# A change to a kernel

A Trainium2 kernel in raw Bass. Each change is traced through the code before it is run; then its result is given, and at the end why.

## The inputs

The reference program's inputs, by name, type and shape:

~~~text
x: float32 [4, 256, 128]
ctx_1024: float32 [4, 512, 128]
L0_xattn_sa_wq: float32 [128, 128]
L0_xattn_sa_wk: float32 [128, 128]
L0_xattn_sa_wv: float32 [128, 128]
L0_xattn_sa_wo: float32 [128, 128]
L0_xattn_ca_wq: float32 [128, 128]
L0_xattn_ca_wk: float32 [128, 128]
L0_xattn_ca_wv: float32 [128, 128]
L0_xattn_ca_wo: float32 [128, 128]
L0_xattn_g_sa: float32 [128]
L0_xattn_b_sa: float32 [128]
L0_xattn_g_qca: float32 [128]
L0_xattn_b_qca: float32 [128]
L0_xattn_g_kca: float32 [128]
L0_xattn_b_kca: float32 [128]
L0_xattn_g_vca: float32 [128]
L0_xattn_b_vca: float32 [128]
L0_xattn_g_out: float32 [128]
L0_xattn_b_out: float32 [128]
L0_xattn_ffn_w1: float32 [512, 128]
L0_xattn_ffn_b1: float32 [512]
L0_xattn_ffn_w2: float32 [128, 512]
L0_xattn_ffn_b2: float32 [128]
L1_xattn_sa_wq: float32 [128, 128]
L1_xattn_sa_wk: float32 [128, 128]
L1_xattn_sa_wv: float32 [128, 128]
L1_xattn_sa_wo: float32 [128, 128]
L1_xattn_samlp_wg: float32 [128, 512]
L1_xattn_samlp_wu: float32 [128, 512]
L1_xattn_samlp_wd: float32 [512, 128]
L1_xattn_ca_wq: float32 [128, 128]
L1_xattn_ca_wk: float32 [128, 128]
L1_xattn_ca_wv: float32 [128, 128]
L1_xattn_ca_wo: float32 [128, 128]
L1_xattn_camlp_wg: float32 [128, 512]
L1_xattn_camlp_wu: float32 [128, 512]
L1_xattn_camlp_wd: float32 [512, 128]
~~~

## The kernel

This version passes the check below. Parts that the changes do not touch are left out, as marked.

~~~python
import concourse.bass as bass
from concourse import mybir
from contextlib import ExitStack
B, TQ, TC, D = 4, 256, 512, 128
H0, DH0 = 16, 8
H1, DH1 = 2, 64
DF = 4 * D
EPS = 1e-5
P = 128
QT = TQ // P
GROUP = 4
GROUPS = H0 // GROUP
PAIRS = H0 // 2
PRODUCTS = 6
STACK = PRODUCTS * 2 * DH0
ROWS = STACK + 6
Q_PART = (0, 0, 0, 1, 1, 2)
K_PART = (0, 1, 2, 0, 1, 0)
SLAB_ORDER = (0, 1, 3, 2, 4, 5)
V_WIDTH = 32
T_KEYS = {"self": TQ, "cross": TC}
TILES = {u: GROUP * QT * T_KEYS[u] // 512 for u in T_KEYS}
WEIGHTS = (
# ... lines 24 to 34 left out
W_TILES = _n
W_FIRST = W_AT["self_wo"]
W_LAYER1 = W_AT["b_self_wq"]
VECTORS = ("g_in", "b_in", "g_k", "b_k", "g_v", "b_v", "g_mid", "b_mid", "g_out", "b_out", "b2", "b1")
V_AT = {n: i for i, n in enumerate(VECTORS)}
C_CENTRE, C_MEAN, C_IDENT, C_ONES, C_VEC = 0, P, 2 * P, 3 * P, 3 * P + 2
C_WIDTH = C_VEC + len(VECTORS) - 1 + DF // P
def attention_steps(u):
    return [("att", u, s, p) for s in range(-2, GROUPS + 1) for p in range(TILES[u])]
LAYER0 = (
    [("load",)]
    + [(k, n) for k in ("ln_centre", "ln_var", "ln_apply") for n in ("in", "ctx")]
    + [("q_proj", "self"), ("k_proj", "self"), ("v_proj", "self"), ("k_proj", "cross"), ("v_proj", "cross")]
    + attention_steps("self")
    + [("att_turn", "self"), ("att_norm", "self"), ("att_back", "self"), ("att_wo", "self")]
    + [("ln_centre", "mid"), ("ln_var", "mid"), ("ln_apply", "mid"), ("q_proj", "cross")]
    + attention_steps("cross")
    + [("att_turn", "cross"), ("att_norm", "cross"), ("att_back", "cross"), ("att_wo", "cross")]
    + [("ln_centre", "out"), ("ln_var", "out"), ("ln_apply", "out")]
    + [("ffn_up", 0), ("ffn_up", 1), ("ffn_down",)]
)
def layer1_half(u):
    n = QT * H1 * T_KEYS[u] // 512
    return (
        [("b_k", u), ("b_v", u), ("b_q", u)]
        + [("b_score", u, t) for t in range(n)]
        + [("b_norm", u, t) for t in range(n)]
        + [("b_turn", u, t) for t in range(n)]
        + [("b_pv", u), ("b_wo", u)]
        + [("b_mlp", u, 0), ("b_mlp", u, 1), ("b_down", u)]
    )
LAYER1 = [("b_load",)] + layer1_half("self") + layer1_half("cross") + [("b_store",)]
def weight(step):
    kind = step[0]
    if kind == "att":
        return 7
    if kind in ("load", "b_load", "b_store", "att_norm"):
        return 0
    if kind in ("b_mlp",):
        return 17
    if kind in ("b_down", "ffn_up", "ffn_down"):
        return 17
    if kind in ("b_score",):
        return 9
    return 8
def merged():
    total0, total1 = sum(map(weight, LAYER0)), sum(map(weight, LAYER1))
    out, n, done0, done1 = [], 0, 0, 0
    for step in LAYER0:
        while n < len(LAYER1) and done1 * total0 <= done0 * total1:
            out.append((1, LAYER1[n]))
            done1 += weight(LAYER1[n])
            n += 1
        out.append((0, step))
        done0 += weight(step)
    return out + [(1, s) for s in LAYER1[n:]]
MERGED = merged()
class Signal:
    def __init__(self, sem, per, first=0, own=None, credit=0):
        self.sem, self.per, self.first, self.own = sem, per, first, per if own is None else own
        self.credit = credit
    def at(self, i, k):
        return i * self.per + (self.credit + self.first + k)
    def before(self, i):
        return i * self.per + (self.credit + self.first + self.own - self.per)
def two_layers(nc, x_t, ctx_t, w_all, c_all, out_t):
    fp32, bf16, u32 = mybir.dt.float32, mybir.dt.bfloat16, mybir.dt.uint32
    ALU = mybir.AluOpType
    ACT = mybir.ActivationFunctionType
    AX = mybir.AxisListType.X
    ctx = ExitStack()
    with ctx:
        def sb(name, shape, dt=fp32):
            return ctx.enter_context(nc.sbuf_tensor(name, shape, dt))
        def signal(name, per):
            return Signal(ctx.enter_context(nc.semaphore(name)), per)
        def shared(name, credit=0, **own):
            sem, first, stages = ctx.enter_context(nc.semaphore(name)), 0, {}
            for stage, n in own.items():
                stages[stage] = Signal(sem, sum(own.values()), first, n, credit)
                first += n
            return stages
        W = sb("weights", [P, W_TILES, P])
        C = sb("constants", [P, C_WIDTH])
# ... lines 119 to 123 left out
        LN_N = {"in": TQ, "ctx": TC, "mid": TQ, "out": TQ}
# ... lines 125 to 164 left out
        ps = ctx.enter_context(nc.psum_tensor("ps", [P, 8, 512], fp32))
        neg_rows = ps[:, 5, :].bitcast(bf16)
        centre, mean, ident = C[:, C_CENTRE:C_CENTRE + P], C[:, C_MEAN:C_MEAN + P], C[:, C_IDENT:C_IDENT + P]
        def w(name, tile=0):
            return W[:, W_AT[name] + tile, :]
        def vec(name, col=0):
            at = C_VEC + V_AT[name] + col
            return C[:, at:at + 1]
        def by_norm(name, ctx_own=1):
            return {"ctx": signal(f"{name}_ctx", ctx_own), **shared(name, **{"in": 1, "mid": 1, "out": 1})}
        US = ("self", "cross")
        const_loaded = signal("const_loaded", 0)
        w_first_loaded = signal("w_first_loaded", 0)
        w_rest_loaded = signal("w_rest_loaded", 0)
        w_layer1_loaded = signal("w_layer1_loaded", 0)
        stacks_clear = signal("stacks_clear", 0)
        stacks_set = signal("stacks_set", 0)
        ones_set = signal("ones_set", 0)
# ... lines 183 to 188 left out
        squared = by_norm("squared")
        variance = by_norm("variance")
        logged = by_norm("logged")
        rooted = by_norm("rooted")
        scaled = by_norm("scaled")
        affine = by_norm("affine", 2)
        q_made = shared("q_made", self=1, cross=1)
        k_made = shared("k_made", self=1, cross=1)
        v_made = shared("v_made", self=1, cross=1)
        q_first = shared("q_first", self=1, cross=1)
        k_first = shared("k_first", self=1, cross=1)
        q_less = shared("q_less", self=1, cross=1)
        k_less = shared("k_less", self=1, cross=1)
        q_split = shared("q_split", self=2, cross=2)
        k_split = shared("k_split", self=2, cross=2)
        v_kept = shared("v_kept", self=1, cross=1)
        q_stacked = shared("q_stacked", self=16 * PRODUCTS, cross=16 * PRODUCTS)
        k_stacked = {u: signal(f"k_stacked_{u}", 32 * PRODUCTS) for u in US}
        scores = shared("scores", self=TILES["self"] * GROUPS, cross=TILES["cross"] * GROUPS)
        maxed = shared("maxed", self=TILES["self"] * GROUPS, cross=TILES["cross"] * GROUPS)
        neg_1 = shared("neg_1", self=GROUPS, cross=GROUPS)
        neg_2 = shared("neg_2", self=GROUPS, cross=GROUPS)
        neg_3 = shared("neg_3", self=GROUPS, cross=GROUPS)
# ... lines 212 to 216 left out
        weighted = shared("weighted", self=GROUPS, cross=GROUPS)
# ... lines 218 to 224 left out
        residual = shared("residual", self=1, cross=1)
# ... lines 226 to 228 left out
        layer0_done = signal("layer0_done", 1)
# ... lines 230 to 256 left out
        b_done = shared("b_done", credit=1, self=1, cross=1)
        stored = shared("stored", credit=16, store=16)["store"]
        LN_SRC = {"in": (x_in, x_loaded, 16), "ctx": (c_in, c_loaded, 16),
                  "mid": (attended["self"], residual["self"], 1), "out": (attended["cross"], residual["cross"], 1)}
        def ln_banks(n):
            if n == "ctx":
                return ps[:, 0, :], ps[:, 1, :]
            return ps[:, 5, 0:TQ], ps[:, 5, TQ:2 * TQ]
        Q_SRC = {"self": (normed["in"], affine["in"]), "cross": (normed["mid"], affine["mid"])}
        K_SRC = {"self": (normed["in"], affine["in"]), "cross": (k_in, affine["ctx"])}
        V_SRC = {"self": (normed["in"], affine["in"]), "cross": (v_in, affine["ctx"])}
        def q_bank(u):
            return ps[:, 2, 0:TQ]
        def k_bank(u):
            return ps[:, 3, 0:TQ] if u == "self" else ps[:, 0, :]
        def v_bank(u):
            return ps[:, 4, 0:TQ] if u == "self" else ps[:, 1, :]
        def b_k_bank(u):
            return ps[:, 6, 0:T_KEYS[u]]
        def b_v_bank(u):
            return ps[:, 7, 0:T_KEYS[u]].rearrange("p (t f) -> p t f", f=P)
        def b_q_bank(u):
            return ps[:, 6, TQ:2 * TQ] if u == "self" else ps[:, 6, 0:TQ]
        def b_tile(u, t):
            return [(t, qt) for qt in range(QT)] if u == "self" else [(t // QT, t % QT)]
        def b_score_bank(u, t, qt):
            return ps[:, 6 + t % 2, qt * TQ:(qt + 1) * TQ] if u == "self" else ps[:, 6 + t % 2, :]
        def reuse(eng, sig, i):
            if not (isinstance(i, int) and i == 0):
                eng.wait_ge(sig.sem, sig.before(i))
        def run(eng, steps):
            for kind, *args in LAYER0:
                if kind in steps:
                    steps[kind](0, *args)
            with eng.Fori(1, B) as b:
                for layer, (kind, *args) in MERGED:
                    if kind in steps:
                        steps[kind](b - 1 if layer else b, *args)
            for kind, *args in LAYER1:
                if kind in steps:
                    steps[kind](B - 1, *args)
        block = ctx.enter_context(nc.Block())
        @block.sync
        def _(sp):
            sp.dma_start(C[:, :], c_all).then_inc(const_loaded.sem, 16)
            sp.sem_inc(stored.sem, stored.credit)
            def load(i):
                reuse(sp, centred["in"], i)
                sp.dma_start(x_in[:, :], x_t[:, bass.ds(i * TQ, TQ)]).then_inc(x_loaded.sem, 16)
                reuse(sp, centred["ctx"], i)
                sp.dma_start(c_in[:, :], ctx_t[:, bass.ds(i * TC, TC)]).then_inc(c_loaded.sem, 16)
                if isinstance(i, int):
                    w_view = w_all.rearrange("p (t n) -> p t n", n=P)
                    sp.dma_start(W[:, 0:W_FIRST, :], w_view[:, 0:W_FIRST, :]).then_inc(w_first_loaded.sem, 16)
                    sp.dma_start(W[:, W_FIRST:W_LAYER1, :], w_view[:, W_FIRST:W_LAYER1, :]).then_inc(w_rest_loaded.sem, 16)
                    sp.dma_start(W[:, W_LAYER1:, :], w_view[:, W_LAYER1:, :]).then_inc(w_layer1_loaded.sem, 16)
                    sp.wait_ge(stacks_clear.sem, 2)
            def part_ready(first, split, i, part):
                if part == 0:
                    sp.wait_ge(first.sem, first.at(i, 1))
                else:
                    sp.wait_ge(split.sem, split.at(i, part))
            def q_proj(i, u):
                for n in SLAB_ORDER:
                    part_ready(q_first[u], q_split[u], i, Q_PART[n])
                    sp.dma_start(q_stack[u][16 * n:16 * n + 16, :, :], q_part[u][Q_PART[n]][:, :])\
                        .then_inc(q_stacked[u].sem, 16)
            def k_proj(i, u):
                for n in (0, 3, 5, 1, 4, 2):
                    part_ready(k_first[u], k_split[u], i, K_PART[n])
                    for hh in range(2):
                        at = 16 * n + DH0 * hh
                        sp.dma_start(k_stack[u][at:at + DH0, :, hh, :],
                                     k_part[u][K_PART[n]][64 * hh:64 * hh + 64, :]).then_inc(k_stacked[u].sem, 16)
            def b_load(i):
                reuse(sp, b_v_kept["cross"], i)
                sp.dma_start(ctx1[:, :], ctx_t[:, bass.ds(i * TC, TC)]).then_inc(ctx1_loaded.sem, 16)
            def b_store(i):
                sp.wait_ge(b_done["cross"].sem, b_done["cross"].at(i, 1))
                sp.dma_start(out_t[:, bass.ds(i * TQ, TQ)], b_out["cross"][:, :]).then_inc(stored.sem, 16)
            run(sp, dict(load=load, q_proj=q_proj, k_proj=k_proj, b_load=b_load, b_store=b_store))
            sp.wait_ge(stored.sem, stored.at(B - 1, 16))
        @block.gpsimd
        def _(pool):
            nc.gpsimd.memset(k_stack["cross"][:].rearrange("p a b t -> p (a b t)").bitcast(u32), 0)\
                .then_inc(stacks_clear.sem, 1)
            nc.gpsimd.memset(zeros[:, :, :], 0.0).then_inc(zeros_set.sem, 1)
            pool.wait_ge(zeros_set.sem, 1)
            def att(i, u, s, p):
                g = s + 1
                if p or not 0 <= g < GROUPS:
                    return
                slot = g % 2
                neg, rest, part = neg_max[:, slot], neg_rest[:, slot], neg_part[:, slot]
                pool.wait_ge(maxed[u].sem, maxed[u].at(i, TILES[u] * (g + 1)))
                if g >= 2:
                    pool.wait_ge(neg_turned[u].sem, neg_turned[u].at(i, g - 1))
                nc.gpsimd.tensor_tensor(part[:, :, :, 0], neg, zeros[:, :, :], ALU.add).then_inc(neg_1[u].sem, 1)
                pool.wait_ge(neg_1[u].sem, neg_1[u].at(i, g + 1))
                nc.gpsimd.tensor_tensor(rest, neg, part[:, :, :, 0], ALU.subtract).then_inc(neg_2[u].sem, 1)
                pool.wait_ge(neg_2[u].sem, neg_2[u].at(i, g + 1))
                nc.gpsimd.tensor_tensor(part[:, :, :, 1], rest, zeros[:, :, :], ALU.add).then_inc(neg_3[u].sem, 1)
                pool.wait_ge(neg_3[u].sem, neg_3[u].at(i, g + 1))
                nc.gpsimd.tensor_tensor(part[:, :, :, 2], rest, part[:, :, :, 1], ALU.subtract)\
                    .then_inc(neg_split[u].sem, 1)
            run(pool, dict(att=att))
        @block.scalar
        def _(act):
            nc.scalar.preload_act_table_set("natural_log_exp_and_others")
            act.wait_ge(const_loaded.sem, 16)
            act.wait_ge(eps_set.sem, 1)
            def ln_centre(i, n):
                act.wait_ge(centred[n].sem, centred[n].at(i, 1))
                nc.scalar.activation(square[n][:, :], ln_banks(n)[0], ACT.Square).then_inc(squared[n].sem, 1)
            def ln_var(i, n):
                act.wait_ge(variance[n].sem, variance[n].at(i, 1))
                nc.scalar.activation(logvar[n][:, :], ln_banks(n)[1], ACT.Ln, bias=eps[:, :]).then_inc(logged[n].sem, 1)
                act.wait_ge(logged[n].sem, logged[n].at(i, 1))
                nc.scalar.activation(rstd[n][:, :], logvar[n][:, :], ACT.Exp, scale=-0.5).then_inc(rooted[n].sem, 1)
            def q_proj(i, u):
                act.wait_ge(q_made[u].sem, q_made[u].at(i, 1))
                nc.scalar.copy(q_part[u][0][:, :], q_bank(u)).then_inc(q_first[u].sem, 1)
            def k_proj(i, u):
                act.wait_ge(k_made[u].sem, k_made[u].at(i, 1))
                nc.scalar.copy(k_part[u][0][:, :], k_bank(u)).then_inc(k_first[u].sem, 1)
            def v_proj(i, u):
                act.wait_ge(v_made[u].sem, v_made[u].at(i, 1))
                if isinstance(i, int):
                    act.wait_ge(stacks_set.sem, 2)
                nc.scalar.copy(v_ones[u][:, :, :, 0:DH0],
                               v_bank(u).rearrange("p (t h d) -> p t h d", h=H0, d=DH0)).then_inc(v_kept[u].sem, 1)
            def keep_heads(i, u, g):
                act.wait_ge(weighted[u].sem, weighted[u].at(i, g + 1))
                nc.scalar.copy(heads_t[:, g, :], ps[:, 4, 0:TQ]).then_inc(heads_kept[u].sem, 1)
            def att(i, u, s, p):
# ... lines 392 to 396 left out
                if p == 0 and s >= 2:
                    act.wait_ge(weighted[u].sem, weighted[u].at(i, s - 1))
                act.wait_ge(scores_t[u].sem, scores_t[u].at(i, n + 1))
                per_head = T_KEYS[u] // 256
                kt = 2 * (p % per_head)
# ... lines 402 to 404 left out
            def att_turn(i, u):
                keep_heads(i, u, GROUPS - 1)
            def att_back(i, u):
                act.wait_ge(heads_back[u].sem, heads_back[u].at(i, 1))
                nc.scalar.copy(heads_f[:, :], ps[:, 5, 0:TQ]).then_inc(heads_done[u].sem, 1)
            def ffn_up(i, m):
                act.wait_ge(ffn_made.sem, ffn_made.at(i, m + 1))
                for t in range(2):
                    nc.scalar.activation(hidden[:, 2 * m + t, :], ps[:, m, t * TQ:(t + 1) * TQ], ACT.Relu,
                                         bias=vec("b1", 2 * m + t)).then_inc(ffn_kept.sem, 1)
            def b_q(i, u):
                act.wait_ge(b_q_made[u].sem, b_q_made[u].at(i, 1))
                nc.scalar.mul(bq[:, :], b_q_bank(u), DH1 ** -0.5).then_inc(b_q_kept[u].sem, 1)
            def b_k(i, u):
                act.wait_ge(b_k_made[u].sem, b_k_made[u].at(i, 1))
                nc.scalar.copy(bk[:, 0:T_KEYS[u]], b_k_bank(u)).then_inc(b_k_kept[u].sem, 1)
            def b_score(i, u, t):
                act.wait_ge(b_maxed[u].sem, b_maxed[u].at(i, t + 1))
                for h, qt in b_tile(u, t):
                    nc.scalar.activation(b_probs[:, h, qt, 0:T_KEYS[u]], b_score_bank(u, t, qt), ACT.Exp,
                                         bias=b_neg[:, h, qt:qt + 1], accum_out=b_sum[:, h, qt:qt + 1])\
                        .then_inc(b_exped[u].sem, 1)
            def b_turn(i, u, m):
                act.wait_ge(b_turned[u].sem, b_turned[u].at(i, m + 1))
                per_head = T_KEYS[u] // 256
                kt = 2 * (m % per_head)
                nc.scalar.copy(b_probs_t[:, m // per_head, kt:kt + 2, :],
                               ps[:, 6 + m % 2, :].rearrange("p (t q) -> p t q", t=2)).then_inc(b_turned_kept[u].sem, 1)
            def b_pv(i, u):
                act.wait_ge(b_weighted[u].sem, b_weighted[u].at(i, 1))
                nc.scalar.copy(b_heads[:, :], ps[:, 6, 0:TQ]).then_inc(b_heads_kept[u].sem, 1)
            def b_mlp(i, u, m):
                act.wait_ge(b_gate_made[u].sem, b_gate_made[u].at(i, m + 1))
                nc.scalar.activation(b_exp[:, m, :], ps[:, 6, :], ACT.Exp, scale=-1.0).then_inc(b_gate_exp[u].sem, 1)
            run(act, dict(ln_centre=ln_centre, ln_var=ln_var, q_proj=q_proj, k_proj=k_proj, v_proj=v_proj,
# ... lines 440 to 442 left out
        def _(dve):
# ... lines 444 to 457 left out
            for u in US:
                for hh in range(2):
                    rows = k_stack[u][STACK:ROWS, :, hh, :]
                    nc.vector.tensor_scalar(rows, rows, C[STACK:ROWS, C_ONES + hh:C_ONES + hh + 1], None, ALU.add)\
                        .then_inc(ones_set.sem, 1)
            def ln_apply(i, n):
                dve.wait_ge(rooted[n].sem, rooted[n].at(i, 1))
                nc.vector.tensor_tensor(unit[n][:, :], ln_banks(n)[0], rstd[n][:, :], ALU.mult).then_inc(scaled[n].sem, 1)
                dve.wait_ge(scaled[n].sem, scaled[n].at(i, 1))
                outs = (("k", k_in), ("v", v_in)) if n == "ctx" else ((n, normed[n]),)
                for name, out in outs:
                    nc.vector.tensor_scalar(out[:, :], unit[n][:, :], vec(f"g_{name}"), vec(f"b_{name}"),
                                            ALU.mult, ALU.add).then_inc(affine[n].sem, 1)
            def split(i, bank, parts, rest, first, less, done):
                dve.wait_ge(first.sem, first.at(i, 1))
                nc.vector.tensor_tensor(rest[:, :], bank, parts[0][:, :], ALU.subtract).then_inc(less.sem, 1)
                dve.wait_ge(less.sem, less.at(i, 1))
                nc.vector.tensor_copy(parts[1][:, :], rest[:, :]).then_inc(done.sem, 1)
                dve.wait_ge(done.sem, done.at(i, 1))
                nc.vector.tensor_tensor(parts[2][:, :], rest[:, :], parts[1][:, :], ALU.subtract).then_inc(done.sem, 1)
            def q_proj(i, u):
                split(i, q_bank(u), q_part[u], q_rest[u], q_first[u], q_less[u], q_split[u])
            def k_proj(i, u):
                split(i, k_bank(u), k_part[u], k_rest[u], k_first[u], k_less[u], k_split[u])
            def place(i, u, g):
                dve.wait_ge(neg_turned[u].sem, neg_turned[u].at(i, g + 1))
                nc.vector.tensor_copy(q_stack[u][STACK:ROWS, 2 * g:2 * g + 2, :],
                                      neg_rows[STACK:ROWS, 0:2 * TQ].rearrange("p (a q) -> p a q", a=2))\
                    .then_inc(neg_placed[u].sem, 1)
            def att(i, u, s, p):
# ... lines 488 to 500 left out
                nc.vector.tensor_reduce(out, src, AX, ALU.max, negate=True).then_inc(maxed[u].sem, 1)
            def att_norm(i, u):
                for qt in range(QT):
                    turned = ps[:, 2 + qt, :].rearrange("p (h c) -> p h c", c=V_WIDTH)
                    dve.wait_ge(heads_turned[u].sem, heads_turned[u].at(i, qt + 1))
                    nc.vector.reciprocal(recip[:, qt, :], turned[:, :, DH0]).then_inc(inverted[u].sem, 1)
                    dve.wait_ge(inverted[u].sem, inverted[u].at(i, qt + 1))
                    nc.vector.tensor_tensor(heads[:, qt, :, :], turned[:, :, 0:DH0],
                                            recip[:, qt, :].unsqueeze(2).to_broadcast([P, H0, DH0]), ALU.mult)\
                        .then_inc(divided[u].sem, 1)
            def att_wo(i, u):
                before = normed["in" if u == "self" else "mid"]
                dve.wait_ge(projected[u].sem, projected[u].at(i, 1))
                nc.vector.tensor_tensor(attended[u][:, :], ps[:, 4, 0:TQ], before[:, :], ALU.add)\
                    .then_inc(residual[u].sem, 1)
            def ffn_down(i):
                reuse(dve, b_residual["self"], i)
                dve.wait_ge(ffn_summed.sem, ffn_summed.at(i, 1))
                nc.vector.scalar_tensor_tensor(x_mid[:, :], ps[:, 2, 0:TQ], vec("b2"), attended["cross"][:, :],
                                               ALU.add, ALU.add).then_inc(layer0_done.sem, 1)
            def b_v(i, u):
                dve.wait_ge(b_v_made[u].sem, b_v_made[u].at(i, 1))
                nc.vector.tensor_copy(bv[:, 0:T_KEYS[u] // P, :], b_v_bank(u)).then_inc(b_v_kept[u].sem, 1)
            def b_score(i, u, t):
                dve.wait_ge(b_scores[u].sem, b_scores[u].at(i, t + 1))
                if u == "self":
                    out, src = b_neg[:, t, :], ps[:, 6 + t % 2, :].rearrange("p (a k) -> p a k", a=QT)
                else:
                    out, src = b_neg[:, t // QT, t % QT:t % QT + 1], ps[:, 6 + t % 2, :]
                nc.vector.tensor_reduce(out, src, AX, ALU.max, negate=True).then_inc(b_maxed[u].sem, 1)
            def b_norm(i, u, t):
                for h, qt in b_tile(u, t):
                    if qt == 0:
                        dve.wait_ge(b_exped[u].sem, b_exped[u].at(i, QT * (h + 1)))
                        nc.vector.reciprocal(b_rec[:, h, :], b_sum[:, h, :]).then_inc(b_inverted[u].sem, 1)
                        dve.wait_ge(b_inverted[u].sem, b_inverted[u].at(i, h + 1))
                    rows = b_probs[:, h, qt, 0:T_KEYS[u]]
                    nc.vector.tensor_scalar(rows, rows, b_rec[:, h, qt:qt + 1], None, ALU.mult)\
                        .then_inc(b_normed[u].sem, 1)
            def b_wo(i, u):
                before = x_mid if u == "self" else b_out["self"]
                dve.wait_ge(b_projected[u].sem, b_projected[u].at(i, 1))
                nc.vector.tensor_tensor(b_attended[u][:, :], ps[:, 7, 0:TQ], before[:, :], ALU.add)\
                    .then_inc(b_residual[u].sem, 1)
            def b_mlp(i, u, m):
                dve.wait_ge(b_gate_exp[u].sem, b_gate_exp[u].at(i, m + 1))
                nc.vector.tensor_scalar(b_gate[:, m, :], b_exp[:, m, :], 1.0, None, ALU.add).then_inc(b_gate_one[u].sem, 1)
# ... lines 548 to 554 left out
                nc.vector.tensor_tensor(b_hidden[:, 2 * m:2 * m + 2, :],
                                        ps[:, 7, :].rearrange("p (t q) -> p t q", t=2),
                                        b_gate[:, m, :].rearrange("p (t q) -> p t q", t=2), ALU.mult)\
                    .then_inc(b_hidden_kept[u].sem, 1)
            def b_down(i, u):
                dve.wait_ge(b_down_made[u].sem, b_down_made[u].at(i, 1))
                if u == "cross":
                    reuse(dve, stored, i)
                nc.vector.tensor_tensor(b_out[u][:, :], ps[:, 6, 0:TQ], b_attended[u][:, :], ALU.add)\
                    .then_inc(b_done[u].sem, 1)
            run(dve, dict(ln_apply=ln_apply, q_proj=q_proj, k_proj=k_proj, att=att, att_norm=att_norm,
                          att_wo=att_wo, ffn_down=ffn_down, b_v=b_v, b_score=b_score, b_norm=b_norm,
                          b_wo=b_wo, b_mlp=b_mlp, b_down=b_down))
        @block.tensor
        def _(pe):
            mm = nc.tensor.matmul
            def ln_centre(i, n):
                src, ready, k = LN_SRC[n]
                if n == "in":
                    reuse(pe, layer0_done, i)
                    if isinstance(i, int):
                        pe.wait_ge(const_loaded.sem, 16)
                pe.wait_ge(ready.sem, ready.at(i, k))
                mm(ln_banks(n)[0], centre, src[:, :], start=True, stop=True).then_inc(centred[n].sem, 1)
            def ln_var(i, n):
                pe.wait_ge(squared[n].sem, squared[n].at(i, 1))
                mm(ln_banks(n)[1], mean, square[n][:, :], start=True, stop=True).then_inc(variance[n].sem, 1)
            def q_proj(i, u):
                src, ready = Q_SRC[u]
                if u == "self" and isinstance(i, int):
                    pe.wait_ge(w_first_loaded.sem, 16)
                pe.wait_ge(ready.sem, ready.at(i, 1))
                mm(q_bank(u), w(f"{u}_wq"), src[:, :], start=True, stop=True).then_inc(q_made[u].sem, 1)
            def k_proj(i, u):
                src, ready = K_SRC[u]
                pe.wait_ge(ready.sem, ready.at(i, 1))
                mm(k_bank(u), w(f"{u}_wk"), src[:, :], start=True, stop=True).then_inc(k_made[u].sem, 1)
            def v_proj(i, u):
                src, ready = V_SRC[u]
                pe.wait_ge(ready.sem, ready.at(i, 1 if u == "self" else 2))
                for t in range(T_KEYS[u] // P):
                    last = mm(v_bank(u)[:, t * P:(t + 1) * P], src[:, t * P:(t + 1) * P], w(f"{u}_wv"),
                              start=True, stop=True)
                last.then_inc(v_made[u].sem, 1)
            def exp_scores(i, u, g, p):
                n = g * TILES[u] + p
                if p == 0:
                    pe.wait_ge(neg_placed[u].sem, neg_placed[u].at(i, g + 1))
                if n >= 2:
                    pe.wait_ge(exped[u].sem, exped[u].at(i, n - 1))
                per_head = T_KEYS[u] // 256
                h = GROUP * g + p // per_head
                for t in range(2):
                    k = P * (2 * (p % per_head) + t)
                    last = mm(ps[:, 2 + n % 2, t * TQ:(t + 1) * TQ], k_stack[u][0:ROWS, h // 2, h % 2, k:k + P],
                              q_stack[u][0:ROWS, h // 2, :], start=True, stop=True)
                last.then_inc(scores_t[u].sem, 1)
            def max_scores(i, u, g, p):
                n = g * TILES[u] + p
                if n == 0:
                    pe.wait_ge(q_stacked[u].sem, q_stacked[u].at(i, 16 * PRODUCTS))
                    pe.wait_ge(k_stacked[u].sem, k_stacked[u].at(i, 32 * PRODUCTS))
                    if u == "self":
                        if isinstance(i, int):
                            pe.wait_ge(ones_set.sem, 4)
                        pe.wait_ge(k_less["cross"].sem, k_less["cross"].at(i, 1))
                        pe.wait_ge(v_kept["cross"].sem, v_kept["cross"].at(i, 1))
                if n >= 2:
                    pe.wait_ge(maxed[u].sem, maxed[u].at(i, n - 1))
                if u == "self":
                    h = GROUP * g + p
                    for qt in range(QT):
                        last = mm(ps[:, n % 2, qt * TQ:(qt + 1) * TQ], q_stack[u][0:STACK, h // 2, qt * P:(qt + 1) * P],
# ... lines 628 to 633 left out
            def weigh(i, u, g, p):
                kts = T_KEYS[u] // P
                if p == 0:
                    pe.wait_ge(exped[u].sem, exped[u].at(i, TILES[u] * (g + 1)))
                    if g == 0:
                        pe.wait_ge(v_kept[u].sem, v_kept[u].at(i, 1))
                    else:
                        pe.wait_ge(heads_kept[u].sem, heads_kept[u].at(i, g))
# ... lines 642 to 646 left out
                if p == TILES[u] - 1:
                    last.then_inc(weighted[u].sem, 1)
            def turn_max(i, u, g):
                pe.wait_ge(neg_split[u].sem, neg_split[u].at(i, g + 1))
                if g:
                    pe.wait_ge(neg_placed[u].sem, neg_placed[u].at(i, g))
                elif isinstance(i, int) and u == "self":
                    pe.wait_ge(stacks_set.sem, 2)
                for pair in range(2):
                    for qt in range(QT):
                        at = pair * TQ + qt * P
                        last = nc.tensor.transpose(
                            neg_rows[STACK:ROWS, at:at + P],
# ... lines 660 to 662 left out
            def att(i, u, s, p):
                if 0 <= s < GROUPS:
                    exp_scores(i, u, s, p)
                if 0 <= s + 2 < GROUPS:
                    max_scores(i, u, s + 2, p)
                if 0 <= s - 1 < GROUPS:
                    weigh(i, u, s - 1, p)
                if p == TILES[u] // 2 and 0 <= s + 1 < GROUPS:
                    turn_max(i, u, s + 1)
            def att_turn(i, u):
                pe.wait_ge(heads_kept[u].sem, heads_kept[u].at(i, GROUPS))
                for qt in range(QT):
                    for g in range(GROUPS):
                        last = nc.tensor.transpose(ps[:, 2 + qt, g * P:(g + 1) * P],
                                                   heads_t[:, g, qt * P:(qt + 1) * P], ident)
                    last.then_inc(heads_turned[u].sem, 1)
            def att_back(i, u):
                for qt in range(QT):
                    pe.wait_ge(divided[u].sem, divided[u].at(i, qt + 1))
                    last = nc.tensor.transpose(ps[:, 5, qt * P:(qt + 1) * P],
                                               heads[:, qt, :, :].rearrange("p h d -> p (h d)"), ident)
                last.then_inc(heads_back[u].sem, 1)
            def att_wo(i, u):
                if isinstance(i, int) and u == "self":
                    pe.wait_ge(w_rest_loaded.sem, 16)
                pe.wait_ge(heads_done[u].sem, heads_done[u].at(i, 1))
                mm(ps[:, 4, 0:TQ], w(f"{u}_wo"), heads_f[:, :], start=True, stop=True).then_inc(projected[u].sem, 1)
            def ffn_up(i, m):
                pe.wait_ge(affine["out"].sem, affine["out"].at(i, 1))
                for t in range(2):
                    last = mm(ps[:, m, t * TQ:(t + 1) * TQ], w("w1", 2 * m + t), normed["out"][:, :],
                              start=True, stop=True)
                last.then_inc(ffn_made.sem, 1)
            def ffn_down(i):
                for t in range(DF // P):
                    pe.wait_ge(ffn_kept.sem, ffn_kept.at(i, t + 1))
                    last = mm(ps[:, 2, 0:TQ], w("w2", t), hidden[:, t, :], start=t == 0, stop=t == DF // P - 1)
                last.then_inc(ffn_summed.sem, 1)
            def b_source(u):
                return (x_mid, layer0_done) if u == "self" else (b_out["self"], b_done["self"])
            def b_k(i, u):
                if u == "self":
                    if isinstance(i, int):
                        pe.wait_ge(layer0_done.sem, layer0_done.at(i, 1))
                    else:
                        pe.wait_ge(layer0_done.sem, layer0_done.at(i, 1))
                        pe.wait_ge(w_layer1_loaded.sem, 16)
                    reuse(pe, b_done["cross"], i)
                    src = x_mid
                else:
                    pe.wait_ge(ctx1_loaded.sem, ctx1_loaded.at(i, 16))
                    pe.wait_ge(b_done["self"].sem, b_done["self"].at(i, 1))
                    src = ctx1
                mm(b_k_bank(u), w(f"b_{u}_wk"), src[:, :], start=True, stop=True).then_inc(b_k_made[u].sem, 1)
            def b_v(i, u):
                src = x_mid if u == "self" else ctx1
                for t in range(T_KEYS[u] // P):
                    last = mm(b_v_bank(u)[:, t, :], src[:, t * P:(t + 1) * P], w(f"b_{u}_wv"), start=True, stop=True)
                last.then_inc(b_v_made[u].sem, 1)
            def b_q(i, u):
                src, ready = b_source(u)
                pe.wait_ge(ready.sem, ready.at(i, 1))
                pe.wait_ge(b_k_kept[u].sem, b_k_kept[u].at(i, 1))
                mm(b_q_bank(u), w(f"b_{u}_wq"), src[:, :], start=True, stop=True).then_inc(b_q_made[u].sem, 1)
            def b_score(i, u, t):
                if t == 0:
                    pe.wait_ge(b_q_kept[u].sem, b_q_kept[u].at(i, 1))
                elif t == 1:
                    pe.wait_ge(b_v_kept[u].sem, b_v_kept[u].at(i, 1))
                else:
                    pe.wait_ge(b_exped[u].sem, b_exped[u].at(i, t - 1))
                for h, qt in b_tile(u, t):
                    f = slice(DH1 * h, DH1 * h + DH1)
                    last = mm(b_score_bank(u, t, qt), bq[f, qt * P:(qt + 1) * P], bk[f, 0:T_KEYS[u]],
                              start=True, stop=True, tile_position=(DH1 * h, 0))
                last.then_inc(b_scores[u].sem, 1)
            def b_turn(i, u, m):
                per_head = T_KEYS[u] // 256
                h = m // per_head
                if m < 2:
                    pe.wait_ge(b_exped[u].sem, b_exped[u].at(i, H1 * QT if m else H1 * QT - 1))
                else:
                    pe.wait_ge(b_turned_kept[u].sem, b_turned_kept[u].at(i, m - 1))
# ... lines 746 to 753 left out
            def b_pv(i, u):
                pe.wait_ge(b_turned_kept[u].sem, b_turned_kept[u].at(i, N1[u]))
                kts = T_KEYS[u] // P
                for kt in range(kts):
                    for h in range(H1):
                        f = slice(DH1 * h, DH1 * h + DH1)
                        last = mm(ps[f, 6, 0:TQ], bv[:, kt, f], b_probs_t[:, h, kt, :],
                                  start=kt == 0, stop=kt == kts - 1, tile_position=(0, DH1 * h))
                last.then_inc(b_weighted[u].sem, 1)
            def b_wo(i, u):
                pe.wait_ge(b_heads_kept[u].sem, b_heads_kept[u].at(i, 1))
                mm(ps[:, 7, 0:TQ], w(f"b_{u}_wo"), b_heads[:, :], start=True, stop=True).then_inc(b_projected[u].sem, 1)
            def b_mlp(i, u, m):
                if m == 0:
                    pe.wait_ge(b_residual[u].sem, b_residual[u].at(i, 1))
# ... lines 769 to 779 left out
                last.then_inc(b_up_made[u].sem, 1)
            def b_down(i, u):
                for t in range(DF // P):
                    if t % 2 == 0:
                        pe.wait_ge(b_hidden_kept[u].sem, b_hidden_kept[u].at(i, t // 2 + 1))
                    if t == 0:
                        pe.wait_ge(b_gate_silu[u].sem, b_gate_silu[u].at(i, 2))
                    last = mm(ps[:, 6, 0:TQ], w(f"b_{u}_wd", t), b_hidden[:, t, :], start=t == 0, stop=t == DF // P - 1)
                last.then_inc(b_down_made[u].sem, 1)
# ... lines 789 to 792 left out
def kernel(**inputs):
# ... lines 794 to 801 left out
    def tiles(m):
        return m.reshape(-1, P, m.shape[1]).transpose(1, 0, 2).reshape(P, -1)
# ... lines 804 to 826 left out
    args = [nc.dram_tensor(n, v.shape, fp32, kind="ExternalInput").ap() for n, v in arrays.items()]
    out = nc.dram_tensor("out_t", (D, B * TQ), fp32, kind="ExternalOutput").ap()
# ... lines 829 to 832 left out
~~~

## The check

Each version is built for the chip and then run in the instruction-level simulator with its race detector on. The run must end, and the outputs must be finite and agree with the reference within bounds. A version can fail by a data race, a semaphore race, a deadlock, NaN or inf, wrong values, a read of memory that it has not written, or a refusal by the build. The simulator fills memory that was never written with NaN and refuses most reads of bytes that still belong to an earlier tile.

## Change 1, to the kernel above

~~~diff
--- before.py
+++ after.py
@@ -41,10 +41,14 @@
 C_WIDTH = C_VEC + len(VECTORS) - 1 + DF // P
 def attention_steps(u):
     return [("att", u, s, p) for s in range(-2, GROUPS + 1) for p in range(TILES[u])]
-LAYER0 = (
+EARLY = (
     [("load",)]
-    + [(k, n) for k in ("ln_centre", "ln_var", "ln_apply") for n in ("in", "ctx")]
-    + [("q_proj", "self"), ("k_proj", "self"), ("v_proj", "self"), ("k_proj", "cross"), ("v_proj", "cross")]
+    + [("ln_centre", "in"), ("ln_centre", "ctx"), ("ln_var", "in"), ("ln_apply", "in")]
+    + [("ln_var", "ctx"), ("ln_apply", "ctx")]
+    + [("q_proj", "self"), ("k_proj", "self"), ("v_proj", "self")]
+)
+MAIN = (
+    [("k_proj", "cross"), ("v_proj", "cross")]
     + attention_steps("self")
     + [("att_turn", "self"), ("att_norm", "self"), ("att_back", "self"), ("att_wo", "self")]
     + [("ln_centre", "mid"), ("ln_var", "mid"), ("ln_apply", "mid"), ("q_proj", "cross")]
@@ -68,27 +72,27 @@
     kind = step[0]
     if kind == "att":
         return 7
-    if kind in ("load", "b_load", "b_store", "att_norm"):
+    if kind in ("load", "b_load", "b_store", "att_norm", "ln_apply", "b_norm"):
         return 0
-    if kind in ("b_mlp",):
+    if kind in ("b_mlp", "b_down", "ffn_up", "ffn_down"):
         return 17
-    if kind in ("b_down", "ffn_up", "ffn_down"):
-        return 17
-    if kind in ("b_score",):
-        return 9
-    return 8
-def merged():
-    total0, total1 = sum(map(weight, LAYER0)), sum(map(weight, LAYER1))
-    out, n, done0, done1 = [], 0, 0, 0
-    for step in LAYER0:
-        while n < len(LAYER1) and done1 * total0 <= done0 * total1:
-            out.append((1, LAYER1[n]))
-            done1 += weight(LAYER1[n])
+    return 9
+def merge(one, other):
+    total1, total2 = sum(weight(x) for _, x in one), sum(weight(x) for _, x in other)
+    out, n, done1, done2 = [], 0, 0, 0
+    for step in one:
+        while n < len(other) and done2 * total1 <= done1 * total2:
+            out.append(other[n])
+            done2 += weight(other[n][1])
             n += 1
-        out.append((0, step))
-        done0 += weight(step)
-    return out + [(1, s) for s in LAYER1[n:]]
-MERGED = merged()
+        out.append(step)
+        done1 += weight(step[1])
+    return out + other[n:]
+def of_batch(offset, steps):
+    return [(offset, x) for x in steps]
+FIRST = merge(of_batch(0, MAIN), of_batch(1, EARLY))
+MIDDLE = merge(of_batch(0, MAIN), of_batch(-1, LAYER1) + of_batch(1, EARLY))
+LAST = merge(of_batch(0, MAIN), of_batch(-1, LAYER1))
 class Signal:
     def __init__(self, sem, per, first=0, own=None, credit=0):
         self.sem, self.per, self.first, self.own = sem, per, first, per if own is None else own
@@ -171,7 +175,8 @@
             at = C_VEC + V_AT[name] + col
             return C[:, at:at + 1]
         def by_norm(name, ctx_own=1):
-            return {"ctx": signal(f"{name}_ctx", ctx_own), **shared(name, **{"in": 1, "mid": 1, "out": 1})}
+            return {"in": signal(f"{name}_in", 1), "ctx": signal(f"{name}_ctx", ctx_own),
+                    **shared(name, mid=1, out=1)}
         US = ("self", "cross")
         const_loaded = signal("const_loaded", 0)
         w_first_loaded = signal("w_first_loaded", 0)
@@ -192,17 +197,17 @@
         rooted = by_norm("rooted")
         scaled = by_norm("scaled")
         affine = by_norm("affine", 2)
-        q_made = shared("q_made", self=1, cross=1)
-        k_made = shared("k_made", self=1, cross=1)
-        v_made = shared("v_made", self=1, cross=1)
-        q_first = shared("q_first", self=1, cross=1)
-        k_first = shared("k_first", self=1, cross=1)
-        q_less = shared("q_less", self=1, cross=1)
-        k_less = shared("k_less", self=1, cross=1)
-        q_split = shared("q_split", self=2, cross=2)
-        k_split = shared("k_split", self=2, cross=2)
-        v_kept = shared("v_kept", self=1, cross=1)
-        q_stacked = shared("q_stacked", self=16 * PRODUCTS, cross=16 * PRODUCTS)
+        q_made = {u: signal(f"q_made_{u}", 1) for u in US}
+        k_made = {u: signal(f"k_made_{u}", 1) for u in US}
+        v_made = {u: signal(f"v_made_{u}", 1) for u in US}
+        q_first = {u: signal(f"q_first_{u}", 1) for u in US}
+        k_first = {u: signal(f"k_first_{u}", 1) for u in US}
+        q_less = {u: signal(f"q_less_{u}", 1) for u in US}
+        k_less = {u: signal(f"k_less_{u}", 1) for u in US}
+        q_split = {u: signal(f"q_split_{u}", 2) for u in US}
+        k_split = {u: signal(f"k_split_{u}", 2) for u in US}
+        v_kept = {u: signal(f"v_kept_{u}", 1) for u in US}
+        q_stacked = {u: signal(f"q_stacked_{u}", 16 * PRODUCTS) for u in US}
         k_stacked = {u: signal(f"k_stacked_{u}", 32 * PRODUCTS) for u in US}
         scores = shared("scores", self=TILES["self"] * GROUPS, cross=TILES["cross"] * GROUPS)
         maxed = shared("maxed", self=TILES["self"] * GROUPS, cross=TILES["cross"] * GROUPS)
@@ -260,17 +265,18 @@
                   "mid": (attended["self"], residual["self"], 1), "out": (attended["cross"], residual["cross"], 1)}
         def ln_banks(n):
             if n == "ctx":
-                return ps[:, 0, :], ps[:, 1, :]
-            return ps[:, 5, 0:TQ], ps[:, 5, TQ:2 * TQ]
+                return ps[:, 7, :], ps[:, 6, :]
+            bank = 6 if n == "in" else 5
+            return ps[:, bank, 0:TQ], ps[:, bank, TQ:2 * TQ]
         Q_SRC = {"self": (normed["in"], affine["in"]), "cross": (normed["mid"], affine["mid"])}
         K_SRC = {"self": (normed["in"], affine["in"]), "cross": (k_in, affine["ctx"])}
         V_SRC = {"self": (normed["in"], affine["in"]), "cross": (v_in, affine["ctx"])}
         def q_bank(u):
-            return ps[:, 2, 0:TQ]
+            return ps[:, 6, 0:TQ] if u == "self" else ps[:, 2, 0:TQ]
         def k_bank(u):
-            return ps[:, 3, 0:TQ] if u == "self" else ps[:, 0, :]
+            return ps[:, 6, TQ:2 * TQ] if u == "self" else ps[:, 2, :]
         def v_bank(u):
-            return ps[:, 4, 0:TQ] if u == "self" else ps[:, 1, :]
+            return ps[:, 7, 0:TQ] if u == "self" else ps[:, 3, :]
         def b_k_bank(u):
             return ps[:, 6, 0:T_KEYS[u]]
         def b_v_bank(u):
@@ -285,16 +291,16 @@
             if not (isinstance(i, int) and i == 0):
                 eng.wait_ge(sig.sem, sig.before(i))
         def run(eng, steps):
-            for kind, *args in LAYER0:
-                if kind in steps:
-                    steps[kind](0, *args)
-            with eng.Fori(1, B) as b:
-                for layer, (kind, *args) in MERGED:
+            def go(b, order):
+                for offset, (kind, *args) in order:
                     if kind in steps:
-                        steps[kind](b - 1 if layer else b, *args)
-            for kind, *args in LAYER1:
-                if kind in steps:
-                    steps[kind](B - 1, *args)
+                        steps[kind](b + offset if offset else b, *args)
+            go(0, of_batch(0, EARLY))
+            go(0, FIRST)
+            with eng.Fori(1, B - 1) as b:
+                go(b, MIDDLE)
+            go(B - 1, LAST)
+            go(B - 1, of_batch(0, LAYER1))
         block = ctx.enter_context(nc.Block())
         @block.sync
         def _(sp):
@@ -305,7 +311,7 @@
                 sp.dma_start(x_in[:, :], x_t[:, bass.ds(i * TQ, TQ)]).then_inc(x_loaded.sem, 16)
                 reuse(sp, centred["ctx"], i)
                 sp.dma_start(c_in[:, :], ctx_t[:, bass.ds(i * TC, TC)]).then_inc(c_loaded.sem, 16)
-                if isinstance(i, int):
+                if isinstance(i, int) and i == 0:
                     w_view = w_all.rearrange("p (t n) -> p t n", n=P)
                     sp.dma_start(W[:, 0:W_FIRST, :], w_view[:, 0:W_FIRST, :]).then_inc(w_first_loaded.sem, 16)
                     sp.dma_start(W[:, W_FIRST:W_LAYER1, :], w_view[:, W_FIRST:W_LAYER1, :]).then_inc(w_rest_loaded.sem, 16)
@@ -317,6 +323,8 @@
                 else:
                     sp.wait_ge(split.sem, split.at(i, part))
             def q_proj(i, u):
+                if u == "self":
+                    reuse(sp, weighted["self"], i)
                 for n in SLAB_ORDER:
                     part_ready(q_first[u], q_split[u], i, Q_PART[n])
                     sp.dma_start(q_stack[u][16 * n:16 * n + 16, :, :], q_part[u][Q_PART[n]][:, :])\
@@ -374,6 +382,8 @@
                 act.wait_ge(logged[n].sem, logged[n].at(i, 1))
                 nc.scalar.activation(rstd[n][:, :], logvar[n][:, :], ACT.Exp, scale=-0.5).then_inc(rooted[n].sem, 1)
             def q_proj(i, u):
+                if u == "self":
+                    reuse(act, weighted["self"], i)
                 act.wait_ge(q_made[u].sem, q_made[u].at(i, 1))
                 nc.scalar.copy(q_part[u][0][:, :], q_bank(u)).then_inc(q_first[u].sem, 1)
             def k_proj(i, u):
@@ -381,7 +391,7 @@
                 nc.scalar.copy(k_part[u][0][:, :], k_bank(u)).then_inc(k_first[u].sem, 1)
             def v_proj(i, u):
                 act.wait_ge(v_made[u].sem, v_made[u].at(i, 1))
-                if isinstance(i, int):
+                if isinstance(i, int) and i == 0:
                     act.wait_ge(stacks_set.sem, 2)
                 nc.scalar.copy(v_ones[u][:, :, :, 0:DH0],
                                v_bank(u).rearrange("p (t h d) -> p t h d", h=H0, d=DH0)).then_inc(v_kept[u].sem, 1)
@@ -464,6 +474,10 @@
                 dve.wait_ge(rooted[n].sem, rooted[n].at(i, 1))
                 nc.vector.tensor_tensor(unit[n][:, :], ln_banks(n)[0], rstd[n][:, :], ALU.mult).then_inc(scaled[n].sem, 1)
                 dve.wait_ge(scaled[n].sem, scaled[n].at(i, 1))
+                if n == "in":
+                    reuse(dve, residual["self"], i)
+                if n == "ctx":
+                    reuse(dve, v_made["cross"], i)
                 outs = (("k", k_in), ("v", v_in)) if n == "ctx" else ((n, normed[n]),)
                 for name, out in outs:
                     nc.vector.tensor_scalar(out[:, :], unit[n][:, :], vec(f"g_{name}"), vec(f"b_{name}"),
@@ -571,27 +585,38 @@
             def ln_centre(i, n):
                 src, ready, k = LN_SRC[n]
                 if n == "in":
-                    reuse(pe, layer0_done, i)
-                    if isinstance(i, int):
+                    if isinstance(i, int) and i == 0:
                         pe.wait_ge(const_loaded.sem, 16)
+                    reuse(pe, k_less["self"], i)
+                    reuse(pe, v_kept["self"], i)
+                    if not isinstance(i, int) or i >= 2:
+                        pe.wait_ge(b_done["cross"].sem, b_done["cross"].at(i - 2, 1))
                 pe.wait_ge(ready.sem, ready.at(i, k))
                 mm(ln_banks(n)[0], centre, src[:, :], start=True, stop=True).then_inc(centred[n].sem, 1)
             def ln_var(i, n):
+                if n == "ctx":
+                    pe.wait_ge(scaled["in"].sem, scaled["in"].at(i, 1))
                 pe.wait_ge(squared[n].sem, squared[n].at(i, 1))
                 mm(ln_banks(n)[1], mean, square[n][:, :], start=True, stop=True).then_inc(variance[n].sem, 1)
             def q_proj(i, u):
                 src, ready = Q_SRC[u]
-                if u == "self" and isinstance(i, int):
-                    pe.wait_ge(w_first_loaded.sem, 16)
+                if u == "self":
+                    if isinstance(i, int) and i == 0:
+                        pe.wait_ge(w_first_loaded.sem, 16)
+                    pe.wait_ge(logged["ctx"].sem, logged["ctx"].at(i, 1))
                 pe.wait_ge(ready.sem, ready.at(i, 1))
                 mm(q_bank(u), w(f"{u}_wq"), src[:, :], start=True, stop=True).then_inc(q_made[u].sem, 1)
             def k_proj(i, u):
                 src, ready = K_SRC[u]
+                if u == "cross":
+                    reuse(pe, layer0_done, i)
                 pe.wait_ge(ready.sem, ready.at(i, 1))
                 mm(k_bank(u), w(f"{u}_wk"), src[:, :], start=True, stop=True).then_inc(k_made[u].sem, 1)
             def v_proj(i, u):
                 src, ready = V_SRC[u]
                 pe.wait_ge(ready.sem, ready.at(i, 1 if u == "self" else 2))
+                if u == "self":
+                    pe.wait_ge(scaled["ctx"].sem, scaled["ctx"].at(i, 1))
                 for t in range(T_KEYS[u] // P):
                     last = mm(v_bank(u)[:, t * P:(t + 1) * P], src[:, t * P:(t + 1) * P], w(f"{u}_wv"),
                               start=True, stop=True)
@@ -602,6 +627,9 @@
                     pe.wait_ge(neg_placed[u].sem, neg_placed[u].at(i, g + 1))
                 if n >= 2:
                     pe.wait_ge(exped[u].sem, exped[u].at(i, n - 1))
+                elif u == "self":
+                    left = k_less["cross"] if n == 0 else v_kept["cross"]
+                    pe.wait_ge(left.sem, left.at(i, 1))
                 per_head = T_KEYS[u] // 256
                 h = GROUP * g + p // per_head
                 for t in range(2):
@@ -614,11 +642,8 @@
                 if n == 0:
                     pe.wait_ge(q_stacked[u].sem, q_stacked[u].at(i, 16 * PRODUCTS))
                     pe.wait_ge(k_stacked[u].sem, k_stacked[u].at(i, 32 * PRODUCTS))
-                    if u == "self":
-                        if isinstance(i, int):
-                            pe.wait_ge(ones_set.sem, 4)
-                        pe.wait_ge(k_less["cross"].sem, k_less["cross"].at(i, 1))
-                        pe.wait_ge(v_kept["cross"].sem, v_kept["cross"].at(i, 1))
+                    if u == "self" and isinstance(i, int) and i == 0:
+                        pe.wait_ge(ones_set.sem, 4)
                 if n >= 2:
                     pe.wait_ge(maxed[u].sem, maxed[u].at(i, n - 1))
                 if u == "self":
@@ -650,7 +675,7 @@
                 pe.wait_ge(neg_split[u].sem, neg_split[u].at(i, g + 1))
                 if g:
                     pe.wait_ge(neg_placed[u].sem, neg_placed[u].at(i, g))
-                elif isinstance(i, int) and u == "self":
+                elif isinstance(i, int) and i == 0 and u == "self":
                     pe.wait_ge(stacks_set.sem, 2)
                 for pair in range(2):
                     for qt in range(QT):
@@ -683,7 +708,7 @@
                                                heads[:, qt, :, :].rearrange("p h d -> p (h d)"), ident)
                 last.then_inc(heads_back[u].sem, 1)
             def att_wo(i, u):
-                if isinstance(i, int) and u == "self":
+                if isinstance(i, int) and i == 0 and u == "self":
                     pe.wait_ge(w_rest_loaded.sem, 16)
                 pe.wait_ge(heads_done[u].sem, heads_done[u].at(i, 1))
                 mm(ps[:, 4, 0:TQ], w(f"{u}_wo"), heads_f[:, :], start=True, stop=True).then_inc(projected[u].sem, 1)
@@ -702,11 +727,11 @@
                 return (x_mid, layer0_done) if u == "self" else (b_out["self"], b_done["self"])
             def b_k(i, u):
                 if u == "self":
-                    if isinstance(i, int):
-                        pe.wait_ge(layer0_done.sem, layer0_done.at(i, 1))
-                    else:
-                        pe.wait_ge(layer0_done.sem, layer0_done.at(i, 1))
+                    pe.wait_ge(layer0_done.sem, layer0_done.at(i, 1))
+                    if not isinstance(i, int):
                         pe.wait_ge(w_layer1_loaded.sem, 16)
+                    if not isinstance(i, int) or i + 1 < B:
+                        pe.wait_ge(k_less["self"].sem, k_less["self"].at(i + 1, 1))
                     reuse(pe, b_done["cross"], i)
                     src = x_mid
                 else:
@@ -716,6 +741,8 @@
                 mm(b_k_bank(u), w(f"b_{u}_wk"), src[:, :], start=True, stop=True).then_inc(b_k_made[u].sem, 1)
             def b_v(i, u):
                 src = x_mid if u == "self" else ctx1
+                if u == "self" and (not isinstance(i, int) or i + 1 < B):
+                    pe.wait_ge(v_kept["self"].sem, v_kept["self"].at(i + 1, 1))
                 for t in range(T_KEYS[u] // P):
                     last = mm(b_v_bank(u)[:, t, :], src[:, t * P:(t + 1) * P], w(f"b_{u}_wv"), start=True, stop=True)
                 last.then_inc(b_v_made[u].sem, 1)
~~~

### Trace

**Step 1. The diff, hunk by hunk.**
- `EARLY`/`MAIN`: `LAYER0` is cut in two, and the norm steps are reordered.
- `weight`, `merge`, `FIRST`/`MIDDLE`/`LAST`: new interleave. EARLY of batch b+1 runs beside MAIN of b, after LAYER1 of b-1.
- `by_norm` and the `q_made`…`q_stacked` dicts: some shared semaphores become separate ones.
- `ln_banks`, `q_bank`, `k_bank`, `v_bank`: "in"/"ctx" norms and the self projections go to banks 6 and 7, cross k/v to banks 2 and 3.
- `run`: prologue, FIRST, Fori(1, B-1), LAST, tail.
- SP: weights load only at i == 0; `q_proj` self gains a `weighted` wait.
- ACT: the same wait in `q_proj`; `stacks_set` only at i == 0.
- DVE `ln_apply`: reuse of `residual["self"]` and `v_made["cross"]`.
- PE: waits change in `ln_centre`, `ln_var`, `q_proj`, `k_proj`, `v_proj`, `exp_scores`, `max_scores`, `b_k`, `b_v`; first-trip conditions change in `turn_max`, `att_wo`.

**Step 2. Can the merge place EARLY too soon and deadlock?** `ln_apply("in")` of b+1 waits on DVE for `residual["self"]` of b, which DVE itself increments in `att_wo`.
- TILES is 4 for self and 8 for cross, and s takes 7 values. MAIN weighs 18 + 196 + 27 + 27 + 392 + 27 + 18 + 51 = 756. EARLY weighs 63, a ratio of 12.
- FIRST: `load` and `ln_centre in` are placed at 0, `ln_centre ctx` at 108, `ln_var in` at 216, `ln_apply in` at 27·12 = 324. `att_wo self` ends at 18 + 196 + 27 = 241, so it comes first.
- MIDDLE: LAYER1 weighs 132 + 168 = 300, the other list 363. EARLY starts once done1 reaches about 625, again past 241.

The waits for `weighted["self"]` and `v_made["cross"]` also point at earlier steps. No cycle here.

**Step 3. Do the reuse values name the right batch?**
- `residual["self"]`: per 2, own 1, so before(i) = 2i-1 = at(i-1,1).
- `weighted["self"]`: per 8, own 4, so before(i) = 8(i-1)+4, the last group of i-1.
- `v_made["cross"]`: before(i) = i = at(i-1,1).
- `b_done["cross"].at(i - 2, 1)` with i = b+1 names b-1, the LAYER1 batch placed ahead of EARLY. For i = 1 it is skipped; no LAYER1 has run by then.

All right.

**Step 4. Are the SBUF buffers safe across batches?**
- `normed["in"]`: PE finished its projections long before, and `residual["self"]` covers the `att_wo` read.
- `k_in`, `v_in`: `v_made["cross"]` comes from the last v matmul, after k in PE program order. The Trainium skill states that matmuls complete in order.
- `q_stack["self"]`, `k_stack["self"]`: SP waits for the final `weighted["self"]` before either set of DMAs.
- `q_part`, `k_part`, `v_ones`: the ACT wait precedes all three copies. DVE's split follows `q_first`/`k_first`.
- The allocation of `square`, `unit`, `rstd` is left out; no claim on their aliasing.

**Step 5. Weights and first-trip waits.** MIDDLE's b is symbolic and takes 1 and 2. `b_k` in it has a non-integer i and waits for `w_layer1_loaded`, so LAST and the tail are covered. `i == 0` occurs in the prologue and FIRST for `w_first`, `w_rest`, `ones_set` and `stacks_set`. Covered.

**Step 6. Banks 2, 3, 0 and 1.** Cross k writes bank 2 after `reuse(pe, layer0_done, i)`, which follows DVE's read of `ps[:, 2, 0:TQ]`. Cross v in bank 3 comes later still. `exp_scores` self n = 0 waits for `k_less["cross"]`, n = 1 for `v_kept["cross"]`: banks 2 and 3, in that order. Banks 0 and 1 were last read by `ffn_up`'s activations, and `ffn_down` on PE waits for all four `ffn_kept`. Safe.

**Step 7. Banks 6 and 7 in the norms.** `ln_centre in` writes bank 6 low and `ln_var in` bank 6 high after `squared`. `ln_var ctx` takes all of bank 6 after `scaled["in"]`. `q_proj` self waits for `logged["ctx"]`, the last read of that bank. `v_proj` self waits for `scaled["ctx"]` before bank 7. LAYER1 re-enters through `k_less["self"]` and `v_kept["self"]` of i+1. These handovers hold.

**Step 8. Is anything unordered inside bank 6 between q and k?** The new lines are `ps[:, 6, 0:TQ] if u == "self"` and `ps[:, 6, TQ:2 * TQ] if u == "self"`. TQ is 256 fp32, so the two halves fill one 2 KiB bank on all 128 partitions. Before, they were banks 2 and 3. PE at batch 0:
- `q_proj`: `mm(q_bank(u), ...)`, then `q_made` becomes 1.
- `k_proj` self: the new reuse is under `if u == "cross"`, so the only wait is `ready.at(i, 1)` on `affine["in"]`, already met for q. The matmul into bank 6 high issues at once.

ACT at batch 0 skips its reuse, waits for `q_made` at 1 and runs `nc.scalar.copy(q_part[u][0][:, :], q_bank(u))`, reading bank 6 low. Nothing orders that read with the k matmul; k waits for neither `q_first` nor `q_less`.

**Step 9. Do disjoint columns save it?** The Trainium skill, on PSUM, says that a TensorE write and a ScalarE or VectorE access to the same bank and quadrant at once raise a collision even at disjoint columns, and that readers mostly get wrong data. The matmul and the copy cover all four quadrants, so the halves give no protection.

**Step 10. A second pair in the same bank.** DVE's q split does `tensor_tensor(rest, bank, parts[0])` on bank 6 low after `q_first`. Meanwhile ACT's k copy waits only for `k_made` and reads bank 6 high, and PE may still be writing k. ACT and DVE reads are unordered too. By contrast `b_q` self, also in the other half of k's bank, carries `pe.wait_ge(b_k_kept[u].sem, ...)`.

**Step 11. Weighing.** Order, semaphore arithmetic and SBUF reuse hold on the printed lines. What remains is bank 6 shared by self q and self k with no edge from q's readers to k's matmul. It is met first in the prologue at batch 0, and the pair is unordered in every batch. The forecast is a PSUM bank conflict reported as a data race; the doubt is whether the detector judges by bank or only by bytes.

Verdict before the run: it fails with a data race (chance of passing: 27 in 100).

### Result

The version failed with a data race.

~~~text
PsumBankConflict: PSUM bank conflict (core 0): Activation READ(ps) and the earlier PE WRITE(ps) both use PSUM bank 6, partitions 0-31, and nothing orders them: the earlier instruction is PE instruction #6 and engine Activation is only synchronized with PE instructions through #5.
Prior Instruction I-2386 :  PE Matmult wait:S[affine_in]>=1 out=[dt.float32@ps_set+3328:[[4096, 128], [1, 256]]] in=[dt.float32@normed_in_set:[[256, 128], [1, 256]], dt.float32@weights_set+128:[[6144, 128], [1, 128]]] start_tensor_calc=True stop_tensor_calc=True tile_size=(128, 128) tile_position=(0, 0)  update:S[k_made_self]++1
Current Instruction I-584 : ACT TensorCopy wait:S[q_made_self]>=1 out=[dt.bfloat16@q_part_self0_set:[[256, 128], [1, 256]]] in=[dt.float32@ps_set+3072:[[4096, 128], [1, 256]]]  update:S[q_first_self]++1
~~~

## Trying a fix

Step 8 found this fault. In the message PE instruction #6, `ps_set+3328`, raising `k_made_self`, is the self k matmul; Activation, synchronized only through #5, reads `ps_set+3072` after `q_made_self`. Step 10's DVE read needs ordering too; `q_less` follows both readers, so `k_proj` waits for that.

~~~diff
--- before.py
+++ after.py
@@ -611,4 +611,6 @@
                 if u == "cross":
                     reuse(pe, layer0_done, i)
+                else:
+                    pe.wait_ge(q_less[u].sem, q_less[u].at(i, 1))
                 pe.wait_ge(ready.sem, ready.at(i, 1))
                 mm(k_bank(u), w(f"{u}_wk"), src[:, :], start=True, stop=True).then_inc(k_made[u].sem, 1)
~~~

DVE raises `q_less` on the instruction that reads q's bank, after ACT's `q_first`, so both q reads precede k's write, and k's readers follow `k_made`. The new risk is a cycle: ACT's q copy waits for `weighted["self"]` of the previous batch, but those PE steps end at 214, before EARLY's q step at 432 in FIRST and later still in MIDDLE. The left-out buffer allocations could still hide a second race. Chance of passing: 86 in 100.

The patched version passed the check.

The run confirms that the wait on `q_less` satisfies the check and brings no deadlock; the patched version was not run on a chip. The patch cures the fault: `q_less` follows both reads of q's bank. Given up in the prologue is the overlap of the self k matmul with ACT's q copy and DVE's subtraction, which the bank does not allow; the layout and the merge stay. The printed lines show no further place to mend.

## Why change 1 failed

The rule that decides the case is the one on the Trainium skill's PSUM page: accesses by two engines to one bank and quadrant need an order, even at disjoint columns. Before the change `k_proj` had no wait on q's readers either; separate banks protected it, q in 2 and k in 3.

A chip could meet the fault: by that page an overlap raises PSUM_COLLISION and readers mostly get wrong data. Whether these accesses overlap in time was not tried on a chip.

The trace in hindsight. The forecast of the trace was right. Steps 8 and 9 decided it, and both hold: the missing edge from q's readers to the k matmul, and the bank-and-quadrant rule that makes disjoint halves no protection. The doubt left in step 11 is settled: the detector judges by bank.

Step 11 is false where it calls the pair unordered in every batch. In `MIDDLE` the merge puts `("ln_apply", "out")` and `("ffn_up", 0)` between the self `q_proj` and the self `k_proj`. DVE raises `affine["out"]` after its q subtraction, which itself follows ACT's q copy, and PE waits for `affine["out"]` in `ffn_up` before it issues the k matmul. So batches 2 and 3 were already ordered; the prologue, batch 0, has no such step between the two.

Step 10's second pair, DVE's q subtraction against ACT's k copy, is a real missing edge that the first run did not report. The patched version orders it as well, since the k matmul, and with it ACT's k copy, comes after that subtraction. Step 4 left the aliasing of `square`, `unit` and `rstd` open; the passing run reported no fault there.

To carry over. When a change packs two matmul outputs into different columns of one PSUM bank on a shared quadrant, check that every two accesses to it from different engines are ordered, directly or through other waits, because bank and quadrant decide a conflict, not column ranges. Letting the second matmul wait for every ScalarE and VectorE read of the first is one way to order it against those reads.
